# A change to a kernel

A Trainium2 kernel in raw Bass. Each change is traced through the code before it is run; then its result is given, and at the end why.

## The inputs

From the reference program:

~~~python
kernel_name = 'mk_lm_tower_d4_tok_ids512_r4_46eee4'
~~~

The reference program's inputs, by name, type and shape:

~~~text
x: int32 [2, 1024]
L0_tok_feature_table: float32 [121, 37]
L0_tok_special_embed: float32 [4, 128]
L0_tok_W1: float32 [37, 64]
L0_tok_b1: float32 [64]
L0_tok_W2: float32 [64, 128]
L0_tok_b2: float32 [128]
L0_attn_Wq: float32 [128, 128]
L0_attn_bq: float32 [128]
L0_attn_Wk: float32 [128, 128]
L0_attn_bk: float32 [128]
L0_attn_Wv: float32 [128, 128]
L0_attn_bv: float32 [128]
L0_ffn_fc1_w: float32 [512, 128]
L0_ffn_fc1_b: float32 [512]
L0_ffn_fc2_w: float32 [64, 512]
L0_ffn_fc2_b: float32 [64]
L1_attn_w_attn: float32 [128, 1544]
L1_attn_w_proj: float32 [512, 128]
L1_ffn_ln_g: float32 [128]
L1_ffn_ln_b: float32 [128]
L1_ffn_w_r: float32 [8, 128]
L1_ffn_b_r: float32 [8]
L1_ffn_W1: float32 [8, 128, 512]
L1_ffn_b1: float32 [8, 512]
L1_ffn_W2: float32 [8, 512, 128]
L1_ffn_b2: float32 [8, 128]
L2_attn_w_qkv: float32 [384, 128]
L2_attn_w_proj: float32 [128, 128]
L2_attn_b_proj: float32 [128]
L2_ffn_pos_w: float32 [128, 1, 3]
L2_ffn_pos_b: float32 [128]
L2_ffn_qkv_w: float32 [384, 128]
L2_ffn_qkv_b: float32 [384]
L2_ffn_wo_w: float32 [128, 128]
L2_ffn_wo_b: float32 [128]
L3_attn_Lambda_re: float32 [64]
L3_attn_Lambda_im: float32 [64]
L3_attn_B: float32 [64, 128, 2]
L3_attn_C: float32 [128, 64, 2]
L3_attn_D: float32 [128]
L3_attn_log_step: float32 [64]
L3_ffn_gate_w: float32 [128, 16]
L3_ffn_gate_b: float32 [16]
L3_ffn_shared_w1: float32 [128, 192]
L3_ffn_shared_b1: float32 [192]
L3_ffn_shared_w2: float32 [96, 128]
L3_ffn_shared_b2: float32 [128]
L3_ffn_shared_act: float32 [5]
L3_ffn_expert_w1: float32 [16, 128, 192]
L3_ffn_expert_b1: float32 [16, 192]
L3_ffn_expert_w2: float32 [16, 96, 128]
L3_ffn_expert_b2: float32 [16, 128]
L3_ffn_expert_act: float32 [16, 5]
~~~

## The kernel

This version passes the check below. Parts that the changes do not touch are left out, as marked.

~~~python
from contextlib import ExitStack
import numpy as np
import concourse.bass as bass
from concourse import mybir
F32 = mybir.dt.float32
I32 = mybir.dt.int32
ACT = mybir.ActivationFunctionType
ALU = mybir.AluOpType
AX = mybir.AxisListType
P = 128
D = 128
B = 2
S = 1024
N = B * S
TILES = N // P
CH = S // P
BF16 = mybir.dt.bfloat16
VOC = 121
EPS = 1e-5
BANK = 512
# ... lines 21 to 38 left out
CONST_COLS = {"ident": 128, "interp": 128, "pairmean": 128, "one": 128, "pid": 1, "quarter": 4, "order": 16,
              "expand": 256, "ropecos": S, "ropesin": S}
FIRST_CONSTS = sum(CONST_COLS.values()) - 2 * S
def constants():
    out = {}
    out["ident"] = np.eye(P, dtype=np.float32)
    half, pos = D // 2, np.linspace(0.0, 1.0, D, dtype=np.float32) * np.float32(D // 2 - 1)
    i0 = np.clip(np.floor(pos).astype(np.int32), 0, half - 2)
    w = pos - i0.astype(np.float32)
    up = np.zeros((D, half), np.float32)
    up[np.arange(D), i0] += 1.0 - w
    up[np.arange(D), i0 + 1] += w
    out["interp"] = np.repeat(up, 2, axis=1) * np.float32(0.5)
# ... lines 52 to 54 left out
    div = np.float32(2.0 * np.pi) / np.power(np.float32(S), np.arange(0, RET_D, 2, dtype=np.float32) / np.float32(RET_D))
    ang = np.arange(S, dtype=np.float32)[:, None] * div[None, :].astype(np.float32)
# ... lines 57 to 65 left out
QUADS = 4
SCORE_UNITS = 10
SCORES = [("near", 0, 0), ("near", 1, 0), ("mid", 1, 0), ("near", 2, 0), ("far", 2, 0), ("far", 2, 1),
          ("near", 3, 0), ("mid", 3, 0), ("far", 3, 0), ("far", 3, 1)]
def layernorm(nc, m, name, src, dst, dstT, gain=None, shift=None):
    with ExitStack() as ctx:
# ... lines 72 to 78 left out
        halves = [slice(k * HALF, (k + 1) * HALF) for k in range(2)]
# ... lines 80 to 117 left out
        def _(act):
            for g in range(TILES // 4):
# ... lines 120 to 123 left out
                else:
                    act.activation(out, ps[:, g, :], ACT.Identity, bias=shift, scale=gain)
# ... lines 126 to 188 left out
def stage_l0_tables(nc, m, w):
    with ExitStack() as ctx:
# ... lines 191 to 198 left out
        count, absent, diag = sb("count", [VOC, B]), sb("absent", [VOC, B]), sb("diag", [VOC, B, VOC])
# ... lines 200 to 213 left out
        SC = float(D) ** -0.5
# ... lines 215 to 245 left out
        def _(act):
# ... lines 247 to 251 left out
            act.activation(hid[:, :], ps_e[0:64, 0:VOC], ACT.Relu, bias=m.tok_b1[:, 0:1]).then_inc(act_step, 1)
# ... lines 253 to 257 left out
            act.activation(qT[:, :], ps_q[:, 0:VOC], ACT.Identity, bias=m.bq[:, 0:1]).then_inc(act_step, 1)
            act.wait_ge(pe_step, 7)
            act.activation(kT[:, :], ps_k[:, 0:VOC], ACT.Identity, bias=m.bk[:, 0:1]).then_inc(act_step, 1)
            act.wait_ge(dve_step, 14)
            for b in range(B):
                act.activation(prob[:, b, :], ps_s[0:VOC, b * VOC:(b + 1) * VOC], ACT.Exp, bias=nmx[:, b:b + 1],
                               scale=SC).then_inc(act_step, 1)
# ... lines 265 to 287 left out
        def _(dve):
# ... lines 289 to 309 left out
            link(dve.tensor_reduce(count[:, :], m.onehot[:, :].rearrange("p (b n) -> p b n", b=B), AX.X, ALU.add))
            link(dve.tensor_scalar(absent[:, :], count[:, :], 0.0, -BIG, ALU.is_equal, ALU.mult))
# ... lines 312 to 320 left out
            for b in range(B):
                ins = dve.tensor_scalar(vw[:, b, :], v[:, :], count[:, b:b + 1], None, ALU.mult)
# ... lines 323 to 333 left out
def stage_l0_ffn(nc, m, w):
    NP = N // 2
    with ExitStack() as ctx:
# ... lines 337 to 385 left out
        def _(act):
# ... lines 387 to 389 left out
            for i in range(8):
                b, c = i // 4, i % 4
                act.wait_ge(hid_ready, i + 1)
                act.activation(hid[:, c, b * BANK:(b + 1) * BANK], ps_h[:, i % 2, :], ACT.Gelu,
                               bias=m.fc1_b[:, c:c + 1]).then_inc(hid_done, 1)
# ... lines 395 to 423 left out
def l1_gates(nc, m, r):
    with ExitStack() as ctx:
# ... lines 426 to 473 left out
            pool.tensor_copy(r.pick[:, :, :], rows[:, :].unsqueeze(2).broadcast_to([P, RET_H, P])).then_inc(picked, 1)
            pool.tensor_copy(r.pickquad[:, :, :].rearrange("p q (h x) -> p (q h) x", x=32),
                             rows[:, :].unsqueeze(2).broadcast_to([P, RET_H, 32])).then_inc(picked, 1)
        @block.scalar
        def _(act):
            act.wait_ge(dve_step, 2)
            act.activation(u[:, :], w1[:, :], ACT.Exp, scale=-1.0).then_inc(act_step, 1)
            act.wait_ge(dve_step, 3)
            act.activation(lw[:, :], w1[:, :], ACT.Ln).then_inc(act_step, 1)
            for t in range(TILES):
                act.wait_ge(v_ready, t + 1)
                act.activation(r.v[:, t, :, 0:RET_D], ps_v[:, t % 2, :].rearrange("p (h d) -> p h d", h=RET_H), ACT.Copy)\
                   .then_inc(v_done, 1)
                if t == TILES - 5:
                    act.wait_ge(split_step, 2)
                    act.activation(r.Lsplit[32:64, :], rest[32:64, :], ACT.Copy)
        @block.vector
        def _(dve):
            steps = [0]
            def link(ins):
                steps[0] += 1
                ins.then_inc(dve_step, 1)
                dve.wait_ge(dve_step, steps[0])
            dve.wait_ge(gates_ready, 1)
            link(dve.tensor_scalar(x[:, :], ps_l[:, 1, 0:TILES * RET_H], GATE_BIAS, None, ALU.add))
            link(dve.scalar_tensor_tensor(w1[:, :], x[:, :], -1.0, x[:, :], ALU.mult, ALU.max))
            dve.wait_ge(act_step, 1)
            link(dve.tensor_scalar(w1[:, :], u[:, :], 1.0, None, ALU.add))
            dve.wait_ge(act_step, 2)
            link(dve.tensor_scalar(w1[:, :], w1[:, :], -1.0, 1e-30, ALU.add, ALU.max))
            link(dve.reciprocal(w1[:, :], w1[:, :]))
            link(dve.tensor_tensor(lw[:, :], lw[:, :], u[:, :], ALU.mult))
            link(dve.tensor_tensor(lw[:, :], lw[:, :], w1[:, :], ALU.mult))
            link(dve.scalar_tensor_tensor(x[:, :], x[:, :], 0.0, lw[:, :], ALU.min, ALU.subtract))
            dve.wait_ge(v_ones, 2)
            link(dve.tensor_copy(spread[:, :, :].rearrange("p t (k z) -> p t k z", k=3)[:, :, :, 0:RET_H],
                                 x[:, :].rearrange("p (t h) -> p t h", h=RET_H).unsqueeze(2).broadcast_to([P, TILES, 3, RET_H])))
            dve.wait_ge(gates_ready, 2)
            for b in range(B):
                lg = ps_g[0:SPLIT, 2 * b:2 * b + 2, :].rearrange("p g n -> p (g n)")
                to = LT[:, b * S:(b + 1) * S]
                ins = dve.tensor_tensor_scan(to, lg, to, 0.0, ALU.add, ALU.add)
            link(ins)
            dve.wait_ge(v_ones, 3)
            dve.tensor_copy(r.Lsplit[0:SPLIT, :], LT[:, :]).then_inc(split_step, 1)
            dve.wait_ge(split_step, 1)
            dve.tensor_tensor(rest[:, :], LT[:, :], r.Lsplit[0:SPLIT, :], ALU.subtract).then_inc(split_step, 1)
            dve.wait_ge(pe_step, 1)
            link(dve.tensor_copy(r.Lcol[:, :, :].rearrange("p t h -> p (t h)"), ps_l[:, 0, 0:TILES * RET_H]))
            dve.wait_ge(split_step, 2)
            dve.tensor_copy(r.Lsplit[64:SPLIT, :], rest[64:SPLIT, :]).then_inc(split_step, 1)
            dve.wait_ge(split_step, 3)
            dve.tensor_tensor(rest[64:SPLIT, :], rest[64:SPLIT, :], r.Lsplit[64:SPLIT, :], ALU.subtract).then_inc(split_step, 1)
            dve.wait_ge(split_step, 4)
            dve.tensor_copy(r.Lsplit[64:SPLIT, :], rest[64:SPLIT, :])
def l1_heads(nc, m, r):
    FAR, MID, NEAR = 0, 1, 2
    RING = 3
    with ExitStack() as ctx:
        def sb(name, shape, dt=F32):
            return ctx.enter_context(nc.sbuf_tensor(f"l1h_{name}", shape, dt))
        sem = signals(nc, m, "l1h_")
        qk = sb("qk", [P, 2, 2, S])
        faded = sb("faded", [P, 3, 2, S])
        fade = sb("fade", [P, 3, S])
        down, up = sb("down", [P, CH - 1]), sb("up", [P, CH - 1])
        turn = sb("turn", [P, 2, 2, BANK])
        score = sb("score", [P, RING, 4, BANK])
        decay = sb("decay", [P, 2, 4, 2 * P])
        rden = sb("rden", [P, 4, 2])
        yn = m.xn[:, :, :].rearrange("p t d -> p (t d)")[:, 0:2 * 512].rearrange("p (a e n) -> p a e n", a=2, e=2)
        yT = sb("yT", [P, 2, BANK])
        work = ctx.enter_context(nc.psum_tensor("l1h_work", [P, 4, BANK], F32))
        yps = ctx.enter_context(nc.psum_tensor("l1h_y", [P, 2, BANK], F32))
        aux = ctx.enter_context(nc.psum_tensor("l1h_aux", [P, 2, BANK], F32))
        turn_filled, turn_used, turn_step, turned = (sem(x) for x in ("turn_filled", "turn_used", "turn_step", "turned"))
        fade_filled, refs_read, fade_ready, faded_ready = (sem(x) for x in ("fade_filled", "refs_read", "fade_ready", "faded_ready"))
        gap_filled, gap_done, exp_done, decay_ready = (sem(x) for x in ("gap_filled", "gap_done", "exp_done", "decay_ready"))
        qk_filled, squared, masked, av_done = (sem(x) for x in ("qk_filled", "squared", "masked", "av_done"))
        den_step, normed, y_flipped, yT_ready, out_filled, added = (
# ... lines 554 to 601 stand in the diff
                return [(2 * c, 0, 0, "raw"), (2 * c + 1, 1, P, "raw"), (2 * c, 1, 2 * P, NEAR)]
            first = 2 * (c - 1) if kind == "mid" else 2 * p
            level = MID if kind == "mid" else FAR
            return [(first + a, e, a * 2 * P + e * P, level) for a in range(2) for e in range(2)]
        @block.tensor
        def _(pe):
            aux_at = [0]
            def aux_bank():
                k = aux_at[0]
                aux_at[0] += 1
                if k >= 2:
                    pe.wait_ge(*freed(*aux_jobs[k - 2]))
                return aux[:, k % 2, :]
            def turn_(n, k):
                half, kind, part = k // 4, 1 - (k // 2) % 2, k % 2
                b, quad = n // 2, n % 2
# ... lines 618 to 625 stand in the diff
                b, quad, c, pair = n // 2, n % 2, k // 2, k % 2
                bank = aux_bank()
                for x in range(2):
                    ins = pe.matmul(bank[:, x * 256:(x + 1) * 256], r.pick[:, 4 * quad + 2 * pair + x, :],
                                    r.Lsplit[:, b * S + c * 256:b * S + (c + 1) * 256], start=True, stop=True)
                ins.then_inc(gap_filled, 1)
            def flip(n, c):
                pe.wait_ge(normed, 4 * n + c + 1)
                bank = aux_bank()
                for z in range(2):
                    for e in range(2):
                        ins = pe.transpose(bank[:, z * 256 + e * P:z * 256 + (e + 1) * P], yn[:, c % 2, e, z * P:(z + 1) * P], m.ident)
                ins.then_inc(y_flipped, 1)
            def out(n, c):
                pe.wait_ge(yT_ready, 4 * n + c + 1)
                bank = aux_bank()
                for e in range(2):
                    for z in range(2):
                        ins = pe.matmul(bank[:, e * P:(e + 1) * P], yT[:, c % 2, z * 256 + e * P:z * 256 + (e + 1) * P],
                                        m.w_proj1[:, 2 * (n % 2) + z, :], start=(z == 0), stop=(z == 1))
                ins.then_inc(out_filled, 1)
            def scores(n, u):
                kind, c, p = SCORES[u]
                half = c // 2
                if kind == "near":
                    pe.wait_ge(turned, 8 * n + 4 * half + 4)
                    pe.wait_ge(faded_ready, 6 * n + 2 * half + 1)
                elif kind == "mid":
                    pe.wait_ge(faded_ready, 6 * n + 2 * half + 2)
                else:
                    pe.wait_ge(faded_ready, 6 * n + 6)
                if 10 * n + u >= 1:
                    pe.wait_ge(squared, 10 * n + u)
                if kind == "near":
                    regions = [(j, slice((2 * c + e) * P, (2 * c + e + 1) * P), at, level) for j, e, at, level in key_block(kind, c, p)]
                else:
                    regions = [(j, slice(2 * c * P, (2 * c + 2) * P), at, level) for j, e, at, level in key_block(kind, c, p) if e == 0]
                for j, t, at, level in regions:
                    for part in range(2):
                        for head in range(4):
                            lanes = slice(32 * head, 32 * head + 32)
                            k = qk[lanes, 1, part, j * P:(j + 1) * P] if level == "raw" else faded[lanes, level, part, j * P:(j + 1) * P]
                            q = qk[lanes, 0, part, t] if level == "raw" else faded[lanes, level, part, t]
                            ins = pe.matmul(work[:, head, at:at + t.stop - t.start], k, q, start=(part == 0), stop=(part == 1))
                ins.then_inc(qk_filled, 1)
            def values(n, u):
                kind, c, p = SCORES[u]
                b, quad, job = n // 2, n % 2, 10 * n + u
                if kind == "near":
                    pe.wait_ge(masked, 4 * n + c + 1)
                    if 4 * n + c >= 1:
                        pe.wait_ge(normed, 4 * n + c)
                pe.wait_ge(squared, job + 1)
                last = u == SCORE_UNITS - 1 or SCORES[u + 1][1] != c
                blocks = key_block(kind, c, p)
                for head in range(4):
                    for i, (j, e, at, level) in enumerate(blocks):
                        to = (head % 2) * 130 + e * 65
                        ins = pe.matmul(yps[:, head // 2, to:to + 65], score[:, job % RING, head, at:at + P], r.v[:, b * CH + j, 4 * quad + head, :],
                                        start=(kind == "near" and head % 2 == 0 and i == 0),
                                        stop=(last and head % 2 == 1 and i == len(blocks) - 1), skip_group_check=True)
                ins.then_inc(av_done, 1)
            pe.wait_ge(m.s_wproj1, 16)
            work_of = {"turn": turn_, "fade": fade_, "gap": gap, "flip": flip, "out": out, "scores": scores, "values": values}
            for kind, n, k in order():
                if kind in work_of:
                    work_of[kind](n, k)
        @block.vector
        def _(dve):
            aux_at = [0]
            def turn_(n, k, bank):
                half, kind, part = k // 4, 1 - (k // 2) % 2, k % 2
                t = slice(half * BANK, (half + 1) * BANK)
                dve.wait_ge(turn_filled, 8 * n + k + 1)
                if k % 2 == 0 and 8 * n + k >= 2:
                    dve.wait_ge(turned, 8 * n + k)
                dve.tensor_tensor(turn[:, part, 0, :], bank, m.ropecos[:, t], ALU.mult)
                dve.tensor_tensor(turn[:, part, 1, :], bank, m.ropesin[:, t], ALU.mult).then_inc(turn_used, 1)
                if part == 1:
                    dve.wait_ge(turn_used, 8 * n + k + 1)
                    if n >= 1:
                        dve.wait_ge(qk_filled, 10 * (n - 1) + (2 if half == 0 else 7))
# ... lines 708 to 720 stand in the diff
                b, quad, c, pair = n // 2, n % 2, k // 2, k % 2
                dve.wait_ge(gap_filled, 8 * n + k + 1)
                if 4 * n + c >= 2:
                    dve.wait_ge(masked, 4 * n + c - 1)
                for x in range(2):
                    head = 2 * pair + x
                    ins = dve.tensor_tensor(decay[:, c % 2, head, :].rearrange("p (e t) -> p e t", e=2),
                                            bank[:, x * 256:(x + 1) * 256].rearrange("p (e t) -> p e t", e=2),
                                            r.Lcol[:, b * CH + 2 * c:b * CH + 2 * c + 2, 4 * quad + head].unsqueeze(2)
                                            .broadcast_to([P, 2, P]), ALU.subtract)
                ins.then_inc(gap_done, 1)
            def mask(n, c):
                u = [i for i, s in enumerate(SCORES) if s[0] == "near" and s[1] == c][0]
                dve.wait_ge(squared, 10 * n + u + 1)
                dve.wait_ge(decay_ready, 4 * n + c + 1)
                s = score[:, (10 * n + u) % RING, :, 0:2 * P]
                dve.tensor_tensor(s, s, decay[:, c % 2, :, :], ALU.mult).then_inc(masked, 1)
            def norm(n, c):
                u = max(i for i, s in enumerate(SCORES) if s[1] == c)
                dve.wait_ge(av_done, 10 * n + u + 1)
                if 4 * n + c >= 2:
                    dve.wait_ge(y_flipped, 4 * n + c - 1)
                y = yps[:, :, 0:260].rearrange("p a (x e d) -> p a x e d", x=2, e=2)
                rd = rden[:, :, :].rearrange("p (a x) e -> p a x e", a=2)
                dve.tensor_scalar(rd, y[:, :, :, :, RET_D], 1e-6, None, ALU.max).then_inc(den_step, 1)
                dve.wait_ge(den_step, 2 * (4 * n + c) + 1)
                dve.reciprocal(rd, rd).then_inc(den_step, 1)
                dve.wait_ge(den_step, 2 * (4 * n + c) + 2)
                for e in range(2):
                    ins = dve.tensor_tensor(yn[:, c % 2, e, :].rearrange("p (a x d) -> p a x d", a=2, x=2), y[:, :, :, e, 0:RET_D],
                                            rd[:, :, :, e].unsqueeze(3).broadcast_to([P, 2, 2, RET_D]), ALU.mult)
                ins.then_inc(normed, 1)
            def out(n, c, bank):
                dve.wait_ge(out_filled, 4 * n + c + 1)
                if 4 * n + c >= 1:
                    dve.wait_ge(added, 4 * n + c)
                hh = m.h[:, (n // 2) * CH + 2 * c:(n // 2) * CH + 2 * c + 2, :]
                dve.tensor_tensor(hh, hh, bank[:, 0:256].rearrange("p (e d) -> p e d", e=2), ALU.add).then_inc(added, 1)
            dve.wait_ge(m.s_consts, 16)
            on_aux = {"turn": turn_, "fade": fade_, "gap": gap, "out": out}
            for kind, n, k in order():
                if kind in ("turn", "fade", "gap", "flip", "out"):
                    if kind in on_aux:
                        on_aux[kind](n, k, aux[:, aux_at[0] % 2, :])
                    aux_at[0] += 1
                elif kind == "mask":
                    mask(n, k)
                elif kind == "norm":
                    norm(n, k)
        @block.scalar
        def _(act):
            aux_at = [0]
            def scores(n, u):
                job = 10 * n + u
                act.wait_ge(qk_filled, job + 1)
                if job >= RING:
# ... lines 777 to 802 stand in the diff
                act.activation(d, d, ACT.Exp).then_inc(exp_done, 1)
            def flip(n, c, bank):
                act.wait_ge(y_flipped, 4 * n + c + 1)
                if 4 * n + c >= 2:
                    act.wait_ge(out_filled, 4 * n + c - 1)
                act.activation(yT[:, c % 2, :], bank, ACT.Copy).then_inc(yT_ready, 1)
            on_aux = {"fade": fade_, "flip": flip}
            for kind, n, k in order():
                if kind in ("turn", "fade", "gap", "flip", "out"):
                    if kind in on_aux:
                        on_aux[kind](n, k, aux[:, aux_at[0] % 2, :])
                    aux_at[0] += 1
                elif kind == "scores":
                    scores(n, k)
                elif kind == "decay":
                    decay_(n, k)
        @block.gpsimd
        def _(pool):
            def decay_(n, c):
                pool.wait_ge(exp_done, 4 * n + c + 1)
                g = decay[:, c % 2, :, :].rearrange("p h (e t) -> p (h e) t", e=2)
                pool.affine_select(out=g, in_=g, compare_op=ALU.is_ge, fill=0.0, base=0, pattern=[[0, 8], [1, P]],
                                   channel_multiplier=-1).then_inc(decay_ready, 1)
            def copy(n, group):
# ... lines 827 to 833 stand in the diff
                for kind in ((1, 0) if level != FAR else (1 - half,)):
                    for part in range(2):
                        if level == FAR:
                            t = slice(half * BANK, (half + 1) * BANK)
                            x, f, y = qk[:, kind, part, t], fade[:, FAR, t], faded[:, FAR, part, t]
                        else:
                            def lanes(a):
                                return a[:, half * BANK:(half + 1) * BANK].rearrange("p (g two c) -> p two g c", two=2, c=span)[:, 1 - kind]
                            x, f, y = lanes(qk[:, kind, part, :]), lanes(fade[:, level, :]), lanes(faded[:, level, part, :])
                        ins = pool.tensor_tensor(y, x, f, ALU.mult)
                ins.then_inc(faded_ready, 1)
            for kind, n, k in order():
                if kind == "decay":
                    decay_(n, k)
                elif kind == "copy":
                    copy(n, k)
def router(nc, m, r, name, E, wrT, extra):
    G = E + extra
    with ExitStack() as ctx:
        def sb(x, shape, dt=F32):
            return ctx.enter_context(nc.sbuf_tensor(f"{name}_{x}", shape, dt))
        sem = signals(nc, m, f"{name}_")
        lg, left, pick, kept = (sb(x, [P, TILES, E]) for x in ("lg", "left", "pick", "kept"))
        mx = sb("mx", [P, 3, TILES])
        ps_l = ctx.enter_context(nc.psum_tensor(f"{name}_ps_l", [P, BANK], F32))
        logits, exps, dve_step = sem("logits"), sem("exps"), sem("dve_step")
        block = ctx.enter_context(nc.Block())
        @block.tensor
        def _(pe):
            pe.wait_ge(r.s_router, r.n_router)
            pe.matmul(ps_l[:, 0:TILES * E].rearrange("p (t e) -> p t e", e=E), m.one[0:1, :],
                      r.b_r[:, :].unsqueeze(1).broadcast_to([1, TILES, E]), start=True, stop=False)
            for t in range(TILES):
                ins = pe.matmul(ps_l[:, t * E:(t + 1) * E], r.hT[:, t * P:(t + 1) * P], wrT, start=False, stop=(t == TILES - 1))
            ins.then_inc(logits, 1)
        @block.scalar
        def _(act):
            act.wait_ge(dve_step, 7)
            act.activation(r.gates[:, :, 0:E], lg[:, :, :], ACT.Exp).then_inc(exps, 1)
        @block.vector
        def _(dve):
            steps = [0]
            def link(ins):
                steps[0] += 1
                ins.then_inc(dve_step, 1)
                dve.wait_ge(dve_step, steps[0])
            def wide(x):
                return x.unsqueeze(2).broadcast_to([P, TILES, E])
            def take(k):
                link(dve.tensor_reduce(mx[:, k, :], left[:, :, :], AX.X, ALU.max))
                link(dve.tensor_tensor(pick[:, :, :], left[:, :, :], wide(mx[:, k, :]), ALU.is_equal))
                link(dve.tensor_tensor(pick[:, :, :], pick[:, :, :], order, ALU.mult))
                link(dve.tensor_reduce(mx[:, 2, :], pick[:, :, :], AX.X, ALU.max))
                link(dve.tensor_tensor(pick[:, :, :], pick[:, :, :], wide(mx[:, 2, :]), ALU.is_equal))
            order = m.order[:, 16 - E:16].unsqueeze(1).broadcast_to([P, TILES, E])
            dve.wait_ge(logits, 1)
            link(dve.tensor_copy(left[:, :, :].rearrange("p t e -> p (t e)"), ps_l[:, 0:TILES * E]))
            take(0)
            link(dve.tensor_tensor(lg[:, :, :], left[:, :, :], wide(mx[:, 0, :]), ALU.subtract))
            dve.tensor_copy(kept[:, :, :], pick[:, :, :])
            link(dve.scalar_tensor_tensor(left[:, :, :], pick[:, :, :], -BIG, left[:, :, :], ALU.mult, ALU.add))
            take(1)
            link(dve.tensor_tensor(kept[:, :, :], kept[:, :, :], pick[:, :, :], ALU.add))
            dve.wait_ge(exps, 1)
            link(dve.tensor_tensor(r.gates[:, :, 0:E], r.gates[:, :, 0:E], kept[:, :, :], ALU.mult))
            link(dve.tensor_reduce(mx[:, 0, :], r.gates[:, :, 0:E], AX.X, ALU.add))
            link(dve.reciprocal(mx[:, 0, :], mx[:, 0, :]))
            link(dve.tensor_tensor(r.gates[:, :, 0:E], r.gates[:, :, 0:E], wide(mx[:, 0, :]), ALU.mult))
            if extra:
                dve.memset(r.gates[:, :, E:G], 1.0)
def l1_experts(nc, m, r):
    E, GROUPS = 8, 4
    UNITS = 2 * GROUPS
    LOOPS = E // 2
    with ExitStack() as ctx:
        def sb(name, shape, dt=F32):
            return ctx.enter_context(nc.sbuf_tensor(f"l1e_{name}", shape, dt))
        sem = signals(nc, m, "l1e_")
        w1, w2, b1 = sb("w1", [P, 2, 512]), sb("w2", [P, 2, 4, D]), sb("b1", [P, 2, 4])
        gT, b2 = sb("gT", [E, N]), sb("b2", [E, D])
# ... lines 914 to 940 left out
        def _(pe):
            def up(it, u):
# ... lines 943 to 951 left out
            def down(it, u):
# ... lines 953 to 968 left out
            up(0, 0)
# ... lines 970 to 977 left out
            with pe.Fori(0, LOOPS - 1) as it:
                for u in range(UNITS):
                    up(it, u + 1)
                    down(it, u)
            for u in range(UNITS):
                if u + 1 < UNITS:
                    up(LOOPS - 1, u + 1)
                down(LOOPS - 1, u)
        @block.scalar
        def _(act):
# ... lines 988 to 992 left out
            with act.Fori(0, LOOPS) as it:
                for u in range(UNITS):
                    act.wait_ge(down_ready, FROM + it * UNITS + max(u - 1, 0))
                    for c in range(4):
                        act.wait_ge(up_ready, FROM + (it * (UNITS * 4) + (4 * u + c + 1)))
                        act.activation(hid[:, u % 2, c, :], ps_u[:, c, :], ACT.Gelu, bias=b1[:, u // 4, c:c + 1]).then_inc(hid_ready, 1)
# ... lines 999 to 1039 left out
def stage_l2_attn(nc, m, w):
    H, HW, ROLL = 8, 16, 32
    GROUPS = TILES // 4
    with ExitStack() as ctx:
# ... lines 1044 to 1058 left out
        oT = sb("oT", [P, S])
        y = sb("y", [P, H, 8, HW])
        yT = sb("yT", [P, S + ROLL])
# ... lines 1062 to 1075 left out
        def _(pe):
# ... lines 1077 to 1088 left out
            for g in range(GROUPS):
# ... lines 1090 to 1103 left out
                for l in range(8):
                    ins = pe.transpose(ps_y[:, l // 4, (l % 4) * P:(l % 4 + 1) * P], oT[:, l:S:8], m.ident)
# ... lines 1106 to 1118 left out
        def _(act):
# ... lines 1120 to 1122 left out
            act.activation(prime[:, :], m.pid, ACT.Exp, scale=-1.0)
# ... lines 1124 to 1126 left out
            for g in range(GROUPS):
                b = g // 2
                act.wait_ge(normed, g + 1)
                act.activation(e[:, :, :, :], s[:, :, :, :], ACT.Exp, scale=float(HW) ** -0.5).then_inc(exps, 1)
                act.wait_ge(o_turned, g + 1)
                if g % 2 == 0:
                    if b >= 1:
                        act.wait_ge(spread, b)
                    act.activation(oT[:, S - ROLL:S], ps_t[:, 0:ROLL], ACT.Copy)
                    act.activation(oT[:, 0:BANK - ROLL], ps_t[:, ROLL:BANK], ACT.Copy).then_inc(oT_in, 1)
                else:
                    act.activation(oT[:, BANK - ROLL:S - ROLL], ps_t[:, :], ACT.Copy).then_inc(oT_in, 1)
# ... lines 1139 to 1148 left out
                to = yT[:, ROLL:ROLL + S].rearrange("p (k h r) -> p k h r", h=H, r=8)
                for half in range(2):
                    act.activation(to[:, 0:15, 4 * half:4 * half + 4, :], of[:, half, 0:15, :, :], ACT.Copy)
                    place = (to[:, 15, 0:4, :] if half == 0 else yT[:, 0:ROLL].rearrange("p (h r) -> p h r", r=8))
# ... lines 1153 to 1230 left out
def topk_prepare(nc, m, r, w):
    with ExitStack() as ctx:
# ... lines 1233 to 1279 left out
        def _(dve):
# ... lines 1281 to 1288 left out
            for b in range(B):
                a, z = b * S, (b + 1) * S
# ... lines 1291 to 1295 left out
def topk_attend(nc, m, r):
    SC = float(D) ** -0.5
# ... lines 1298 to 1300 left out
    with ExitStack() as ctx:
# ... lines 1302 to 1308 left out
        left = sb("left", [P, 4, S])
        ex = sb("ex", [P, 4, S])
# ... lines 1311 to 1314 left out
        ps_s = ctx.enter_context(nc.psum_tensor("ta_ps_s", [P, 2, S], F32))
        ps_t = ctx.enter_context(nc.psum_tensor("ta_ps_t", [P, S], F32))
# ... lines 1317 to 1328 left out
        def place(eng, pair):
            at = Core()
            at.pair, at.item0, at.tile0 = pair, pair * PAIR, pair * 2
            at.key0 = [(pair + k) // (PAIRS // B) * S for k in range(2)]
# ... lines 1333 to 1346 left out
        def projected(seq, k):
            kind, grp, half = [(0, 0, 0), (0, 1, 0), (1, 0, 0), (1, 0, 1), (1, 1, 0), (1, 1, 1), (0, 0, 1), (0, 1, 1)][k]
            tokens = slice(seq * S + half * BANK, seq * S + (half + 1) * BANK)
# ... lines 1350 to 1352 left out
        def _(pe):
            def project(seq, k, bank):
                kind, grp, tokens = projected(seq, k)
                return pe.matmul(bank, r.wpad[:, kind, grp, :], r.xc[:, tokens], start=True, stop=True)
# ... lines 1357 to 1366 left out
            def step(at, i, last):
# ... lines 1368 to 1393 left out
                if i < FIRST and i % 2 == 0:
                    if i >= 2:
                        pe.wait_ge(late_v_done, i // 2)
                    for k in range(2):
                        t, out = slice(S + (i + k) * P, S + (i + k + 1) * P), ps_o[:, (2 + k) * P:(3 + k) * P]
# ... lines 1399 to 1426 left out
        def _(act):
            def fetch_values(tile):
                act.activation(vseq[:, :, :, 0:TW + 1], r.v[:, bass.ds(tile, CH), :, :], ACT.Copy).then_inc(v_in, 1)
            def copy_projection(seq, k, bank):
                kind, grp, tokens = projected(seq, k)
                return act.activation((qT, kT)[kind][:, grp, tokens], bank, ACT.Identity, bias=r.bpad[:, kind, grp:grp + 1])
            def all_exp(at, i):
                act.wait_ge(first_out, at.item0 + (i + 1))
                act.nop(nofuse=True)
                act.activation(ex[:, i % 4, :], ps_s[:, i % 2, :], ACT.Exp, bias=ntop[:, i % 4:i % 4 + 1], scale=SC).then_inc(s_free, 1)
            def turn(at, i):
                act.wait_ge(turned, at.item0 + (i + 1))
                act.activation(exT[:, i % 2, :, :].rearrange("p j q -> p (j q)"), ps_t[:, :], ACT.Copy).then_inc(exT_in, 1)
            def step(at, i, last):
# ... lines 1441 to 1443 left out
                if i < PAIR or not last:
                    act.wait_ge(left_ready, n + 1)
                    act.activation(left[:, i % 4, :], left[:, i % 4, :], ACT.Exp, bias=ntop[:, i % 4:i % 4 + 1], scale=SC).then_inc(left_exp, 1)
# ... lines 1447 to 1452 left out
                if 1 <= i <= PAIR or (i > PAIR and not last):
                    turn(at, i - 1)
# ... lines 1455 to 1467 left out
            act.activation(prime[:, :], m.pid, ACT.Exp, scale=-1.0)
# ... lines 1469 to 1548 left out
def ssm_memory(nc, m, ctx):
# ... lines 1550 to 1553 left out
    r.cos, r.sin, r.fade = sb("cos", [P, S]), sb("sin", [P, S]), sb("fade", [P, 1])
# ... lines 1555 to 1558 left out
def ssm_prepare(nc, m, r, w, sp_loads, act_loads, w_first, w_turn):
    ST = SSM_ST
    with ExitStack() as ctx:
# ... lines 1562 to 1566 left out
        names = ("step angle turns r half sh sr c s a b den t1 t2 gr gi magr pc ps").split()
        v = {name: small[:, i:i + 1] for i, name in enumerate(names)}
        power = sb("power", [P, 2, 12])
        tmp = sb("tmp", [P, 2, S // 2])
# ... lines 1571 to 1597 left out
        def _(act):
# ... lines 1599 to 1601 left out
            act.activation(v["step"], r.par[:, 2:3], ACT.Exp).then_inc(act_step, 1)
            act.wait_ge(act_step, 1)
            act.activation(r.fade[:, :], r.par[:, 0:1], ACT.Exp, scale=v["step"]).then_inc(act_step, 1)
# ... lines 1605 to 1610 left out
            act.activation(r.w2[:, ST:P], ps_b[:, 0:ST], ACT.Copy, scale=-1.0)
# ... lines 1612 to 1632 left out
        def _(dve):
# ... lines 1634 to 1641 left out
            link(dve.tensor_scalar(v["turns"], v["angle"], 1.0 / TWO_PI, ROUND, ALU.mult, ALU.add))
            link(dve.tensor_scalar(v["turns"], v["turns"], ROUND, None, ALU.subtract))
            link(dve.scalar_tensor_tensor(v["r"], v["turns"], -TWO_PI_HI, v["angle"], ALU.mult, ALU.add))
            link(dve.scalar_tensor_tensor(v["r"], v["turns"], -(TWO_PI - TWO_PI_HI), v["r"], ALU.mult, ALU.add))
            link(dve.tensor_scalar(v["r"], v["r"], PI_BELOW, -PI_BELOW, ALU.min, ALU.max))
            link(dve.tensor_scalar(v["half"], v["r"], 0.5, None, ALU.mult))
# ... lines 1648 to 1654 left out
            link(dve.tensor_scalar(v["a"], power[:, 0, 0:1], r.fade[:, 0:1], 1.0, ALU.mult, ALU.subtract))
            link(dve.tensor_tensor(v["b"], power[:, 1, 0:1], r.fade[:, 0:1], ALU.mult))
# ... lines 1657 to 1680 left out
def ssm_run(nc, m, r):
    JOBS = N // BANK
    with ExitStack() as ctx:
# ... lines 1684 to 1695 left out
        def _(pe):
# ... lines 1697 to 1702 left out
            for j in range(JOBS):
# ... lines 1704 to 1709 left out
                for t in range(4):
                    c = slice(t * P, (t + 1) * P)
# ... lines 1712 to 1716 left out
        def _(dve):
# ... lines 1718 to 1721 left out
            for j in range(JOBS):
                k, c = j % 2, slice((j % 2) * BANK, (j % 2 + 1) * BANK)
# ... lines 1724 to 1730 left out
                dve.tensor_tensor_scan(y[:, j, :], r.fade[:, 0:1].broadcast_to([P, BANK]), z[:, k, :], start, ALU.mult, ALU.add)\
# ... lines 1732 to 1740 left out
        def _(pool):
            for j in range(JOBS):
                k, c = j % 2, slice((j % 2) * BANK, (j % 2 + 1) * BANK)
# ... lines 1744 to 1748 left out
def stage_l3_ffn(nc, m, w):
    G = L3_E + 1
    with ExitStack() as ctx:
# ... lines 1752 to 1757 left out
        r.bias = sb("bias", [L3_I, 2, G])
# ... lines 1759 to 1778 left out
def l3_expert_scalars(nc, m, r):
    G = L3_E + 1
    with ExitStack() as ctx:
# ... lines 1782 to 1794 left out
        def _(act):
            act.wait_ge(dve_step, 1)
            act.activation(ex[:, :, :], size[:, :, :], ACT.Exp, scale=-1.0).then_inc(act_step, 1)
# ... lines 1798 to 1800 left out
        def _(dve):
# ... lines 1802 to 1815 left out
            dve.tensor_copy(r.bias[:, 0, :], ps[0:L3_I, 0:G])
            dve.tensor_tensor(r.bias[:, 1, :], ps[0:L3_I, G:2 * G], shift[0:L3_I, :], ALU.add)
# ... lines 1818 to 1821 left out
def l3_experts(nc, m, r, w):
# ... lines 1823 to 1825 left out
    with ExitStack() as ctx:
# ... lines 1827 to 1830 left out
        gate, sig, up_, te = (sb(x, [L3_I, GROUPS, BANK]) for x in ("gate", "sig", "up", "te"))
# ... lines 1832 to 1864 left out
        def _(pe):
            def up(it, u):
# ... lines 1867 to 1875 left out
            def down(it, u):
# ... lines 1877 to 1891 left out
            up(0, 0)
# ... lines 1893 to 1900 left out
            up(0, 1)
            up(0, 2)
            with pe.Fori(0, LOOPS) as it:
                for u in range(UNITS):
                    up(it, u + 3)
                    down(it, u)
            up(LOOPS, 3)
            for u in range(GROUPS):
                down(LOOPS, u)
        @block.scalar
        def _(act):
            def fetch(it, u):
# ... lines 1913 to 1915 left out
                act.activation(gate[:, g, :], ps_g[0:L3_I, u % 2, :], ACT.Identity, bias=r.bias[:, 0, bass.ds(e, 1)]).then_inc(g_out, 1)
                act.wait_ge(u_ready, FROM + n + 1)
                act.nop(nofuse=True)
                act.activation(up_[:, g, :], ps_u[0:L3_I, u % 2, :], ACT.Identity, bias=r.bias[:, 1, bass.ds(e, 1)]).then_inc(u_out, 1)
            def sigmoid(it, u):
# ... lines 1921 to 1923 left out
                act.activation(sig[:, g, :], gate[:, g, :], ACT.Sigmoid, scale=r.raw_act[0:L3_I, bass.ds(e, 1), 0]).then_inc(sig_ready, 1)
# ... lines 1925 to 1987 left out
def tower_memory(nc, m, ctx):
# ... lines 1989 to 1991 left out
    at, part = 0, {}
    for name, width in CONST_COLS.items():
        part[name] = m.consts[:, at:at + width]
        at += width
# ... lines 1996 to 2046 left out
def kernel(**inputs):
    import concourse.bacc as _bacc
    from concourse.bass_utils import run_bass_kernel_spmd as _run
# ... lines 2050 to 2055 left out
    out = nc.dram_tensor("out_0_dram", (B, S, D), F32, kind="ExternalOutput").ap()
# ... lines 2057 to 2059 left out
~~~

## The check

Each version is built for the chip and then run in the instruction-level simulator with its race detector on. The run must end, and the outputs must be finite and agree with the reference within bounds. A version can fail by a data race, a semaphore race, a deadlock, NaN or inf, wrong values, a read of memory that it has not written, or a refusal by the build. The simulator fills memory that was never written with NaN and refuses most reads of bytes that still belong to an earlier tile.

## Change 1, to the kernel above

~~~diff
--- before.py
+++ after.py
@@ -554,48 +554,51 @@
             sem(x) for x in ("den_step", "normed", "y_flipped", "yT_ready", "out_filled", "added"))
         block = ctx.enter_context(nc.Block())
         def order():
-            def turns(n, half):
-                return [("turn", n, 4 * half + k) for k in range(4)] if n < QUADS else []
-            def fades(n):
-                return [("fade", n, 0), ("fade", n, 1)] if n < QUADS else []
-            def gaps(n, c):
-                return [("gap", n, 2 * c), ("gap", n, 2 * c + 1), ("decay", n, c)] if n < QUADS else []
-            def copies(n, *groups):
-                return [("copy", n, g) for g in groups] if n < QUADS else []
-            def tail(n, c, kind):
-                return [(kind, n, c)] if n >= 0 else []
-            yield from gaps(0, 0)
-            yield from turns(0, 0)
-            yield from fades(0)
-            yield from copies(0, 0, 1)
-            yield from gaps(0, 1)
-            yield from turns(0, 1)
-            yield from copies(0, 2, 3)
-            after = {
-                0: lambda n: [("mask", n, 0)] + tail(n - 1, 3, "norm") + copies(n, 4, 5) + tail(n - 1, 2, "out"),
-                1: lambda n: [("mask", n, 1)] + tail(n, 0, "norm") + tail(n - 1, 3, "flip") + gaps(n, 2),
-                2: lambda n: turns(n + 1, 0)[0:2] + tail(n, 0, "flip") + tail(n - 1, 3, "out"),
-                3: lambda n: [("mask", n, 2)] + tail(n, 1, "norm") + turns(n + 1, 0)[2:4] + tail(n, 0, "out"),
-                4: lambda n: tail(n, 1, "flip") + gaps(n, 3),
-                5: lambda n: fades(n + 1),
-                6: lambda n: [("mask", n, 3)] + tail(n, 2, "norm") + copies(n + 1, 0, 1) + tail(n, 1, "out"),
-                7: lambda n: turns(n + 1, 1)[0:2],
-                8: lambda n: tail(n, 2, "flip") + turns(n + 1, 1)[2:4] + gaps(n + 1, 0),
-                9: lambda n: copies(n + 1, 2, 3) + gaps(n + 1, 1),
-            }
+            def on(n, *events):
+                return [(kind, n, k) for kind, k in events] if 0 <= n < QUADS else []
+            first = {0: [("gap", 2), ("gap", 3), ("decay", 1), ("turn", 4)],
+                     1: [("turn", 5), ("turn", 6), ("turn", 7), ("fade", 1), ("copy", 2), ("copy", 3), ("fade", 2)]}
+            def before_values(n, u):
+                return {
+                    0: lambda: on(n, ("mask", 0)) + (on(n, ("gap", 3), ("decay", 1)) if n else on(n, *first[0][0:3])),
+                    1: lambda: on(n, ("mask", 1), ("gap", 5), ("decay", 2)),
+                    2: lambda: on(n + 1, ("turn", 0)),
+                    3: lambda: on(n, ("mask", 2)) + on(n + 1, ("turn", 1)),
+                    4: lambda: on(n + 1, ("turn", 2)) + on(n, ("gap", 7), ("decay", 3)),
+                    5: lambda: on(n + 1, ("turn", 3)),
+                    6: lambda: on(n, ("mask", 3)) + on(n + 1, ("fade", 0), ("copy", 0), ("copy", 1)),
+                    7: lambda: on(n + 1, ("turn", 4)),
+                    8: lambda: on(n + 1, ("turn", 5)),
+                    9: lambda: on(n + 1, ("turn", 6), ("gap", 1), ("decay", 0)),
+                }[u]()
+            def after_values(n, u):
+                return {
+                    0: lambda: on(n - 1, ("norm", 3)) + on(n, ("gap", 4)) + (on(n, ("turn", 4)) if n == 0 else on(n, ("fade", 2))),
+                    1: lambda: on(n, ("norm", 0)) + on(n - 1, ("flip", 3)) + (on(n, *first[1]) if n == 0 else on(n, ("copy", 4), ("copy", 5))),
+                    2: lambda: on(n, ("flip", 0)) + on(n - 1, ("out", 3)) + (on(n, ("copy", 4), ("copy", 5)) if n == 0 else []),
+                    3: lambda: on(n, ("norm", 1), ("out", 0), ("gap", 6)),
+                    4: lambda: on(n, ("flip", 1)),
+                    5: lambda: on(n, ("out", 1)),
+                    6: lambda: on(n, ("norm", 2)) + on(n + 1, ("fade", 1)),
+                    7: lambda: on(n, ("flip", 2)),
+                    8: lambda: on(n, ("out", 2)) + on(n + 1, ("gap", 0)),
+                    9: lambda: on(n + 1, ("turn", 7), ("gap", 2), ("copy", 2), ("copy", 3)),
+                }[u]()
+            yield from on(0, *[("turn", k) for k in range(4)], ("gap", 0), ("gap", 1), ("decay", 0), ("fade", 0), ("copy", 0), ("copy", 1))
             for n in range(QUADS + 1):
                 for u in range(SCORE_UNITS if n < QUADS else 3):
                     if n < QUADS:
                         yield "scores", n, u
+                        yield from before_values(n, u)
                     if n * SCORE_UNITS + u >= 1 and (n < QUADS or u == 0):
                         yield ("values",) + divmod(n * SCORE_UNITS + u - 1, SCORE_UNITS)
                     if n < QUADS:
-                        yield from after[u](n)
+                        yield from after_values(n, u)
                     else:
-                        yield from (tail(n - 1, 3, "norm") + tail(n - 1, 2, "out"), tail(n - 1, 3, "flip"), tail(n - 1, 3, "out"))[u]
+                        yield from on(n - 1, (("norm", "flip", "out")[u], 3))
         aux_jobs = [job for job in order() if job[0] in ("turn", "fade", "gap", "flip", "out")]
         def freed(kind, n, k):
-            return {"turn": (turn_used, 8 * n + k + 1), "fade": (fade_ready, n + 1), "gap": (gap_done, 8 * n + k + 1),
+            return {"turn": (turn_used, 8 * n + k + 1), "fade": (fade_ready, 3 * n + k + 1), "gap": (gap_done, 8 * n + k + 1),
                     "flip": (yT_ready, 4 * n + k + 1), "out": (added, 4 * n + k + 1)}[kind]
         def key_block(kind, c, p):
             if kind == "near":
@@ -618,8 +621,8 @@
                 lanes = m.w_attn[:, kind * HD + quad * 256:kind * HD + (quad + 1) * 256].rearrange("p (c two) -> p two c", two=2)
                 pe.matmul(aux_bank(), lanes[:, part, :], m.xnT[:, b * S + half * BANK:b * S + (half + 1) * BANK],
                           start=True, stop=True).then_inc(turn_filled, 1)
-            def fade_(n, half):
-                b = n // 2
+            def fade_(n, k):
+                b, half = n // 2, k % 2
                 pe.matmul(aux_bank(), r.pickquad[:, n % 2, :], r.Lsplit[:, b * S + half * BANK:b * S + (half + 1) * BANK],
                           start=True, stop=True).then_inc(fade_filled, 1)
             def gap(n, k):
@@ -708,13 +711,15 @@
                         dve.wait_ge(faded_ready, 6 * (n - 1) + 5 + half)
                     dve.tensor_tensor(qk[:, kind, 0, t], turn[:, 0, 0, :], turn[:, 1, 1, :], ALU.subtract).then_inc(turned, 1)
                     dve.tensor_tensor(qk[:, kind, 1, t], turn[:, 1, 0, :], turn[:, 0, 1, :], ALU.add).then_inc(turned, 1)
-            def fade_(n, half, bank):
-                dve.wait_ge(fade_filled, 2 * n + half + 1)
-                if half == 0 and n >= 1:
-                    dve.wait_ge(fade_ready, n)
-                first, count = (P, 3) if half == 0 else (0, 4)
-                to = slice(0, 3) if half == 0 else slice(3, 7)
-                at = bank.rearrange("p (i t) -> p i t", t=P)[:, first // P:4, 0]
+            def fade_(n, k, bank):
+                if k == 2:
+                    return
+                dve.wait_ge(fade_filled, 3 * n + k + 1)
+                if n >= 1:
+                    dve.wait_ge(fade_ready, 3 * n)
+                first = 1 - k
+                to = slice(0, 3) if k == 0 else slice(3, 7)
+                at = bank.rearrange("p (i t) -> p i t", t=P)[:, first:4, 0]
                 dve.tensor_scalar(down[:, to], at, -0.5, None, ALU.mult)
                 dve.tensor_scalar(up[:, to], at, 0.5, None, ALU.mult).then_inc(refs_read, 1)
             def gap(n, k, bank):
@@ -777,26 +782,28 @@
                     act.wait_ge(av_done, job - RING + 1)
                 width = 384 if SCORES[u][0] == "near" else BANK
                 act.activation(score[:, job % RING, :, 0:width], work[:, :, 0:width], ACT.Square, scale=float(RET_D) ** -0.5).then_inc(squared, 1)
-            def fade_(n, half, bank):
-                act.wait_ge(refs_read, 2 * n + 2)
-                if half == 0 and n >= 1:
+            def fade_(n, k, bank):
+                half, t0 = k % 2, (k % 2) * BANK
+                act.wait_ge(fade_filled, 3 * n + k + 1)
+                act.wait_ge(refs_read, 2 * n + min(k + 1, 2))
+                if n >= 1:
                     act.wait_ge(faded_ready, 6 * n)
-                far = act.activation
-                t0 = half * BANK
-                ref = {0: 3, 1: 1 + 4 * half}
-                if half == 0:
-                    far(fade[:, FAR, 0:BANK], bank, ACT.Exp, bias=up[:, 3:4], scale=-0.5)
-                else:
-                    far(fade[:, FAR, BANK:S], bank, ACT.Exp, bias=down[:, 3:4], scale=0.5)
-                far(fade[:, MID, t0:t0 + 256], bank[:, 0:256], ACT.Exp, bias=up[:, ref[1]:ref[1] + 1], scale=-0.5)
-                far(fade[:, MID, t0 + 256:t0 + 512], bank[:, 256:512], ACT.Exp, bias=down[:, ref[1]:ref[1] + 1], scale=0.5)
+                def toward(level, a, width, ref):
+                    act.activation(fade[:, level, t0 + a:t0 + a + width], bank[:, a:a + width], ACT.Exp, bias=up[:, ref:ref + 1], scale=-0.5)
+                def past(level, a, width, ref):
+                    return act.activation(fade[:, level, t0 + a:t0 + a + width], bank[:, a:a + width], ACT.Exp, bias=down[:, ref:ref + 1],
+                                          scale=0.5)
+                if k == 2:
+                    act.activation(fade[:, FAR, 0:BANK], bank, ACT.Exp, bias=up[:, 3:4], scale=-0.5).then_inc(fade_ready, 1)
+                    return
+                if k == 1:
+                    past(FAR, 0, BANK, 3)
+                toward(MID, 0, 256, 1 + 4 * half)
+                past(MID, 256, 256, 1 + 4 * half)
                 for g in range(2):
-                    k = 4 * half + 2 * g
-                    far(fade[:, NEAR, t0 + g * 256:t0 + g * 256 + P], bank[:, g * 256:g * 256 + P], ACT.Exp, bias=up[:, k:k + 1], scale=-0.5)
-                    ins = far(fade[:, NEAR, t0 + g * 256 + P:t0 + (g + 1) * 256], bank[:, g * 256 + P:(g + 1) * 256], ACT.Exp,
-                              bias=down[:, k:k + 1], scale=0.5)
-                if half == 1:
-                    ins.then_inc(fade_ready, 1)
+                    toward(NEAR, g * 256, P, 4 * half + 2 * g)
+                    ins = past(NEAR, g * 256 + P, P, 4 * half + 2 * g)
+                ins.then_inc(fade_ready, 1)
             def decay_(n, c):
                 act.wait_ge(gap_done, 8 * n + 2 * c + 2)
                 d = decay[:, c % 2, :, :]
@@ -827,7 +834,7 @@
                 half, level = [(0, NEAR), (0, MID), (1, NEAR), (1, MID), (0, FAR), (1, FAR)][group]
                 last_read = [1, 2, 6, 7, 9, 9][group]
                 span = {NEAR: P, MID: 2 * P, FAR: 4 * P}[level]
-                pool.wait_ge(fade_ready, n + 1)
+                pool.wait_ge(fade_ready, 3 * n + (1, 1, 2, 2, 3, 2)[group])
                 pool.wait_ge(turned, 8 * n + 4 * half + 4)
                 if n >= 1:
                     pool.wait_ge(qk_filled, 10 * (n - 1) + last_read + 1)
~~~

### Trace

1. The hunks, in order.
   - order(): the sequence of turn, fade, gap, decay, copy, mask, norm, flip and out changes; aux still has 2 banks. freed() for a fade becomes fade_ready at 3n+k+1.
   - PE fade_: half = k % 2, with a third fade k=2 that repeats half 0.
   - DVE fade_: k=2 returns early; fade_filled is counted by 3; fade_ready 3n is awaited for n >= 1; columns of down/up.
   - ACT fade_: new waits on fade_filled and refs_read, FAR half 0 moved to k=2, one fade_ready increment per k.
   - Pool copy: threshold 3n + (1,1,2,2,3,2)[group].

2. The emitted order for n=0. Prologue: turn 0-3, gap 0, gap 1, decay 0, fade 0, copy 0, copy 1. u=0: scores 0, mask 0, gap 2, gap 3, decay 1, then gap 4, turn 4. u=1: scores 1, mask 1, gap 5, decay 2, values 0, norm 0, turn 5-7, fade 1, copy 2, copy 3, fade 2. u=2: scores 2, turn(1,0), values 1, flip 0, copy 4, copy 5. u=3: scores 3, mask 2, turn(1,1), values 2, norm 1, out 0, gap 6. u=4: turn(1,2), gap 7, decay 3, values 3, flip 1. first[0][0:3] omits turn 4, which after_values(0,0) supplies, so turn 4 occurs once.

3. Each job once for n >= 1? Gaps: 0 after u=8, 1 before 9, 2 after 9 of quad n-1; then 3 before 0, 4 after 0, 5 before 1, 6 after 3, 7 before 4. Turns 0-3 come before 2,3,4,5; 4,5,6 before 7,8,9; 7 after 9. Fades: 0 before 6, 1 after 6, 2 after 0 of the next quad. Copies: 0,1 before 6; 2,3 after 9; 4,5 after 1. All are ascending, so cumulative counts on turn_used, gap_done, fade_ready and faded_ready keep their meaning. Quad 4 yields values(3,9), norm 3, flip 3, out 3; out(3,2) came after u=8 of quad 3.

4. Do the three engines keep the same bank parity? PE calls aux_bank() once in each of turn_, fade_, gap, flip, out. DVE and ACT add 1 to aux_at for each such kind, and the DVE early return for k=2 is inside fade_, before the caller's `aux_at[0] += 1`. Parity agrees.

5. Can a fade bank be overwritten early, or be read by two engines together? Reuse waits for fade_ready 3n+k+1. ACT increments it on its last activation of that k, after waiting `refs_read, 2 * n + min(k + 1, 2)`. For n=1: k=0 needs 3, k=1 needs 4, k=2 needs 4. DVE reads the bank only for k=0 and k=1 and increments refs_read on its second read. So DVE is out of the bank before ACT enters, and both before PE. ACT's own `act.wait_ge(fade_filled, 3 * n + k + 1)` covers k=2: at n=0 it needs 3, and the third PE fade gives 3.

6. Reference columns. k=0: first=1, three columns at 128, 256, 384 into 0:3. k=1: first=0, four columns at 512, 640, 768, 896 into 3:7. Half 0 reads MID 1 and NEAR 0, 2; half 1 reads MID 5 and NEAR 4, 6; FAR reads 3. k=0 uses none of 3:7, so refs_read 2n+1 suffices. FAR half 0 moved to k=2 because its bias up[:,3] comes from k=1, and refs_read 2n+2 precedes it. Scale signs match the old ones, with `half, t0 = k % 2, (k % 2) * BANK` giving 0, 512, 0. All of fade[level, 0:1024] is still written.

7. Overwriting down/up and fade for the next quad. DVE waits fade_ready 3n, which is all three fades of quad n-1. At n=1 that is 3, reached after u=1 of quad 0, well before fade(1,0) at u=6. ACT waits faded_ready 6n, so all six pool copies have read the old fade; copies 4 and 5 stand after u=2 (n=0) or u=1.

8. Do the pool copies read written fade? Groups 0,1 use half 0 NEAR/MID, fade k=0, threshold 3n+1. Groups 2,3 use half 1, threshold 3n+2. Group 4 is FAR half 0, threshold 3n+3. Group 5 is FAR half 1, written in k=1, threshold 3n+2. The turned wait 8n+4 or 8n+8 holds for q and k. Overwrite of faded: last_read 1,2,6,7,9,9 still matches the SCORES units that read each level and half.

9. Turns of the next quad interleave with scores. turn(1,1) stands before values(0,2) and writes qk keys half 0. It waits qk_filled 2 (near c=0, 1, the only raw reads of half 0) and faded_ready 5 (copies 0, 1, 4). Both are earlier in the order. turn(1,5) needs qk_filled 7 and faded_ready 6: scores(0,6) and copy 5 are earlier. Turn scratch waits turned 8n+k at even k.

10. The decay slots. gap(0,4) goes to slot 0 and waits masked 1; mask 0 is before it on DVE. gap 6 needs masked 4n+2, mask 1 done. gap(1,0) needs masked 3, mask 2 at u=3. gap(1,2) after u=9 needs masked 4, mask 3 at u=6. mask(n,1) needs decay_ready 4n+2, decay 1 before u=0's values. mask 3 needs decay 3 at u=4. Each mask waits for the affine_select of its own c, and no gap of the same slot stands in between.

11. The output chain. norm 0/1/2/3 stand after values 0/2/5/9, the last unit of each c, and before the next c's near values (1, 3, 6, next 0), which wait normed. norm(1,0) needs y_flipped 3: flip 2 after u=7. norm(1,1) needs 4: flip(0,3) after u=1 of quad 1. flip(1,0) needs out_filled 3: out 2 after u=8. flip(1,1) needs 4: out(0,3) after u=2. out(n,c) always follows flip(n,c). Added counts stay ordered.

12. Deadlock: is any awaited event later in the common order? scores: u=0 wants copy 0, u=2 copy 1, u=3 turn 7 and copy 2, u=4 copies 4 and 5 (faded_ready 6n+6), u=7 copy 3; all earlier for n=0 and n >= 1. copy 0 of n+1 wants turned 8(n+1)+4, turn 3 before u=5. copy 2 of n+1 wants turn 7, listed just ahead. ACT scores wants av_done job-2, values two iterations back. Within an event the flow is PE, DVE, ACT or ACT, pool. Every engine follows one order and every wait points backward, so no cycle forms.

13. The first job is now turn rather than gap. Both take operands made before this block (w_attn, xnT, pick, Lsplit), and the block entry is unchanged. PE's first wait on turn_used comes at turn 2, for turn 0, which DVE serves after s_consts. The matmul fill of one aux bank, 512 fp32, is exactly one 2 KiB bank as the Trainium skill's PSUM page gives it. No buffer grows.

14. Weighing. No fault was met. The riskiest new access is pool group 4 reading FAR half 0 written by the third fade; the 3n+3 threshold closes it, with `act.wait_ge(faded_ready, 6 * n)` closing the reverse direction. The forecast is a pass, with residual risk in an unnoticed order dependence.

Verdict before the run: it passes the check (chance of passing: 90 in 100).

### Result

The version passed the check. It also gave the right result on a Trainium2 chip.

## Why change 1 passed

A near version deadlocked:

~~~text
DeadlockException: Deadlock detected!
simulate(): machine quiescent with 15 timeline(s) still parked — deadlock:
  Core 0: DVE waits for PE, PE waits for DVE.
  The program has branches, so an instruction said to be still to come may never run.
  Core 0: DVE is stuck at I-3046 (EventSemaphore, just before kernel.py:705): l1h_turn_filled (Sem142) is 8 and must be >= 9. PE I-1229 (Matmult, kernel.py:622) would add 1, but PE is stuck at it; 23 more instructions would add to it.
[cut]
~~~

From that version to this one:

~~~diff
--- before.py
+++ after.py
@@ -557,6 +557,6 @@
             def on(n, *events):
                 return [(kind, n, k) for kind, k in events] if 0 <= n < QUADS else []
-            first = {0: [("gap", 2), ("gap", 3), ("decay", 1), ("turn", 4)], 1: [("turn", 5), ("turn", 6), ("fade", 1)],
-                     2: [("turn", 7), ("copy", 2), ("copy", 3), ("fade", 2)]}
+            first = {0: [("gap", 2), ("gap", 3), ("decay", 1), ("turn", 4)],
+                     1: [("turn", 5), ("turn", 6), ("turn", 7), ("fade", 1), ("copy", 2), ("copy", 3), ("fade", 2)]}
             def before_values(n, u):
                 return {
@@ -576,5 +576,5 @@
                     0: lambda: on(n - 1, ("norm", 3)) + on(n, ("gap", 4)) + (on(n, ("turn", 4)) if n == 0 else on(n, ("fade", 2))),
                     1: lambda: on(n, ("norm", 0)) + on(n - 1, ("flip", 3)) + (on(n, *first[1]) if n == 0 else on(n, ("copy", 4), ("copy", 5))),
-                    2: lambda: on(n, ("flip", 0)) + on(n - 1, ("out", 3)) + (on(n, *first[2], ("copy", 4), ("copy", 5)) if n == 0 else []),
+                    2: lambda: on(n, ("flip", 0)) + on(n - 1, ("out", 3)) + (on(n, ("copy", 4), ("copy", 5)) if n == 0 else []),
                     3: lambda: on(n, ("norm", 1), ("out", 0), ("gap", 6)),
                     4: lambda: on(n, ("flip", 1)),
~~~

The change could most easily have broken where quad 0 hands over to quad 1. DVE `turn_` waits on a cumulative count, `dve.wait_ge(turn_filled, 8 * n + k + 1)`, so the turns must be issued in ascending order across quads. `before_values(0, 2)` issues turn 0 of quad 1. `first[1]` holds `("turn", 5), ("turn", 6), ("turn", 7)` and runs after `scores` unit 1, so eight turns precede it. The ninth matmul then meets the wait for 9.

The near version put `("turn", 7)` in `first[2]`, which ran after that turn of quad 1. PE had then filled turns 0 to 6 and turn 0 of quad 1, which makes 8. DVE waited for 9, as the message prints. The add had to come from turn 7's matmul. Between the two turns only flip 0 takes a bank, so turn 7 reuses the bank of turn 0 of quad 1, and `pe.wait_ge(*freed(*aux_jobs[k - 2]))` asks for `turn_used` at 9. DVE would post that only after its blocked wait. The message names the DVE wait and the stuck `Matmult`; that PE's unmet wait is `turn_used` is likely, read from the code.

The rule comes from the code: a wait for one job by a running total, such as `8 * n + k + 1`, holds only if jobs are issued in counted order. In this version every later quad keeps it too, since turn 7 comes after unit 9 and the following turn 0 before unit 2's values.

The trace in hindsight. Steps 2 and 3 decided it together: step 2 lists "turn 5-7" at u=1 ahead of "turn(1,0)" at u=2, and step 3 ties ascending order to the cumulative counts. Step 3 argues only for n >= 1, so the crossing from quad 0 to quad 1, where the near version hung, rests on the list in step 2. Step 12 closes the cycle question in general terms. Step 14 names the copy of FAR half 0 as the riskiest access, not this crossing. Step 13 rests on left-out lines for who writes w_attn and xnT. The simulator pass settles that doubt and the order doubt for the simulator; the separate chip run gave the right result.

To carry over. When a change reorders jobs whose waits use cumulative counts such as `8 * n + k + 1`, list the jobs across the hand-over from one outer index to the next, the special first trip included, and check that each kind stays ascending. Then check the two-bank reuse wait at any crossing.
